# A change to a kernel

A Trainium2 kernel in Tile. Each change is traced through the code before it is run; then its result is given, and at the end why.

## The inputs

From the reference program:

~~~python
kernel_name = 'mk_pixart_seq_d1_seqx_r4_8f379d'
~~~

The reference program's inputs, by name, type and shape:

~~~text
x: float32 [8, 512, 256]
cond_1024: float32 [8, 256]
ctx_1024: float32 [8, 64, 256]
L0_xcond_ln_gamma: float32 [256]
L0_xcond_ln_beta: float32 [256]
L0_xcond_Wq: float32 [256, 256]
L0_xcond_Wk: float32 [256, 256]
L0_xcond_Wv: float32 [256, 256]
L0_xcond_router_W: float32 [768, 3]
L0_xcond_router_b: float32 [3]
L0_xcond_e_w1: float32 [3, 768, 512]
L0_xcond_e_b1: float32 [3, 512]
L0_xcond_e_w2: float32 [3, 512, 256]
L0_xcond_e_b2: float32 [3, 256]
L0_xcond_gate_w1: float32 [768, 256]
L0_xcond_gate_b1: float32 [256]
L0_xcond_gate_w2: float32 [256, 256]
L0_xcond_gate_b2: float32 [256]
L0_xcond_out_w: float32 [256, 256]
L0_xcond_out_b: float32 [256]
~~~

## The kernel

This version passes the check below. Parts that the changes do not touch are left out, as marked.

~~~python
from contextlib import ExitStack
import concourse.bass as bass
import concourse.tile as tile
from concourse import mybir
from concourse.masks import make_identity
from concourse._compat import with_exitstack
F32 = mybir.dt.float32
AF = mybir.ActivationFunctionType
ALU = mybir.AluOpType
AX = mybir.AxisListType
PSUM = bass.MemoryType.PSUM
@with_exitstack
# ... lines 13 to 36 left out
):
    nc = tc.nc
    P = 128
    B, T, H = x.shape
    CT = context.shape[1]
    E, C3, RH = e_w1.shape
    KH = H // P
    NT = T // P
    RC = RH // P
    NE = E * RC
# ... lines 47 to 49 left out
    ED = E - 1
# ... lines 51 to 53 left out
    const = ctx.enter_context(tc.tile_pool(name="const", bufs=1))
    dram = ctx.enter_context(tc.tile_pool(name="dram", bufs=2, space=bass.MemoryType.DRAM))
    setup = ctx.enter_context(tc.tile_pool(name="setup", bufs=2))
    xpool = ctx.enter_context(tc.tile_pool(name="xpool", bufs=2))
    npool = ctx.enter_context(tc.tile_pool(name="npool", bufs=2))
    work = ctx.enter_context(tc.tile_pool(name="work", bufs=2))
    hpool = ctx.enter_context(tc.tile_pool(name="hpool", bufs=1))
    psum = ctx.enter_context(tc.tile_pool(name="psum", bufs=1, space=PSUM))
    spare = []
    bank_of = {}
    def bank(i, name):
        ps = psum.tile([P, 512], F32, tag=f"b{i}", name=name)
        bank_of[ps.name] = i
        return ps
    def spares(*banks):
        spare[:] = banks
    def misc(name):
        spare.append(spare.pop(0))
        return bank(spare[-1], name)
# ... lines 73 to 82 left out
    TB = 32
    NH = T // 2
    NJ = NH // TB
# ... lines 86 to 92 left out
    def load_x(b):
        x_sb[b] = xpool.tile([P, NT, H], F32, tag="x", name=f"x_{b}")
        j, a = b // 2, b % 2
        if j == 0:
            rows = x[b].rearrange("(t p) d -> p t d", p=P)
# ... lines 98 to 102 left out
    def load_x_blocks(b):
        S["xb", b] = xpool.tile([P, KH, T], F32, tag="xb", name=f"xb_{b}")
# ... lines 105 to 109 left out
    NX = B * CT // P
# ... lines 111 to 125 left out
    rows = scr[:, P : 2 * P]
# ... lines 127 to 162 left out
    w1 = const.tile([P, 2 * KH, R0 + ED], F32, tag="w1", name="w1")
# ... lines 164 to 174 left out
        (a11, a12), (a21, a22) = a
# ... lines 176 to 205 left out
    vT = const.tile([P, KH, B * CT], F32, tag="vT", name="vT")
# ... lines 207 to 223 left out
    def wake(n):
        if not ps_wake:
            ps_wake.append(misc("ps_wake"))
# ... lines 227 to 229 left out
    def small_transposes():
        pt = either("pt_rows")
        nc.tensor.transpose(pt[:, :P], rows, ident)
        nc.vector.tensor_copy(cols, pt[:, :NR])
        nc.gpsimd.tensor_copy(b2T[:, :, :E], b2_c.rearrange("p e k -> p k e"))
        nc.vector.tensor_copy(
            condT[:, :, :B], pt[:, NR : NR + KH * B].rearrange("p (b k) -> p k b", k=KH)
        )
    def context_transposes(d):
        pt = either(f"pt_ctx_{d}").rearrange("p (k b t q) -> p k b t q", k=KH, b=B, t=NX // 2)
        for k in range(KH):
            for t in range(NX // 2):
                nc.tensor.transpose(
                    pt[:, k, :, t, :], ctx_sb[:, d * (NX // 2) + t, k : H : KH], ident
                )
        dst = ctxT.rearrange("p k (b h c) -> p (k b) h c", b=B, h=2)[:, :, d, :]
        src = pt.rearrange("p k b t q -> p (k b) (t q)")
        (nc.scalar.copy if d else nc.vector.tensor_copy)(dst, src)
    def transpose_weights(dst, w_sb, name, evacuate, in_order=False):
        pt = either(f"pt_{name}")
        for k in range(KH):
            for i in range(KH):
                nc.tensor.transpose(
                    pt[:, k * H + i * P : k * H + (i + 1) * P], w_sb[:, i, k * P : (k + 1) * P], ident
                )
        if in_order:
            dst = dst.rearrange("p k (q i) -> p k i q", i=KH)
            pt = pt.rearrange("p (k i q) -> p k i q", k=KH, i=KH)
        else:
            dst = dst.rearrange("p k n -> p (k n)")
        evacuate(dst, pt)
    def project(w_sb, src, evacuate, name, ms=range(KH), parts=1):
        def part(t, h):
            return t.rearrange("p (b h c) -> p b h c", b=B, h=parts)[:, :, h, :]
# ... lines 264 to 272 left out
    def keep_v(m, ps):
        nc.scalar.copy(vT[:, m, :], ps)
    def join_keys():
        ps = either("ps_kq").rearrange("p (m n) -> p m n", n=H)
# ... lines 277 to 282 left out
        nc.scalar.copy(wkqT, ps)
    def keep_m(m, ps):
        ps = ps.rearrange("p (b c) -> p b c", c=CT)
        first = m0[:, m * B : (m + 1) * B]
        nc.scalar.copy(first, ps[:, :, 0])
        nc.vector.tensor_tensor(
            mr[:, m, :, 1:], ps[:, :, 1:], first.unsqueeze(2).to_broadcast([P, B, CT - 1]), ALU.subtract
        )
    rbias = const.tile([P, NP, ED], F32, tag="rbias", name="rbias")
    def row_half(i):
        return slice(i * CT, (i + 1) * CT)
    rbd = dram.tile([2, NP, ED], F32, tag="rbd", name="rbd")
    def router_anchor():
        ps = either("ps_rb")
        for k in range(KH):
            nc.tensor.matmul(
                ps[:ED, :B], rwd[:, 2 * KH + k, :], condT[:, k, :B], start=(k == 0), stop=False
            )
        for k in range(KH):
            nc.tensor.matmul(
                ps[:ED, :B], rw2[:, k, :ED], beta_c[:, k : k + 1].to_broadcast([P, B]),
                start=False, stop=(k == KH - 1),
            )
        dst = rrow.rearrange("e (i j) -> e j i", i=2)
        src = ps[:ED, :B].rearrange("e (j i) -> e j i", i=2)
        nc.scalar.activation(dst, src, AF.Identity, bias=rb_c[:, 0:1])
    def store_router_anchor():
        nc.gpsimd.dma_start(rbd.rearrange("i j e -> e (i j)"), rrow)
    def load_router_column():
        nc.gpsimd.dma_start(
            rw_all.rearrange("p d e -> p (d e)"),
            router_W[:H, :].rearrange("d e -> (d e)").partition_broadcast(P),
        )
        nc.gpsimd.dma_start(gamma_all, ln_gamma.partition_broadcast(P))
    def router_column():
        nc.gpsimd.tensor_tensor(gg, rw_all[:, :, ED], rw_all[:, :, 0], ALU.subtract)
        nc.gpsimd.tensor_tensor(gg, gg, gamma_all, ALU.mult)
    def spread_router_bias():
        for i in range(2):
            nc.gpsimd.dma_start(
                rbias[row_half(i), :, :].rearrange("p j e -> p (j e)"),
                rbd[i].rearrange("j e -> (j e)").partition_broadcast(CT),
            )
    def store_router_rows(j):
        S["vrd", j] = dram.tile([2, ED, CT], F32, tag="vrd", name=f"vrd_{j}")
        for i in range(2):
            nc.gpsimd.dma_start(
                S["vrd", j][i].rearrange("e c -> c e"), S["vw", j][row_half(i), R0:]
            )
    def spread_router_rows(j):
        vrd = S.pop(("vrd", j))
        S["vr", j] = work.tile([P, ED, 2, TB], F32, tag="vr", name=f"vr_{j}", bufs=1)
        for i in range(2):
            nc.gpsimd.dma_start(
                S["vr", j][row_half(i), :, :, :].rearrange("p e g c -> p (e g c)"),
                vrd[i].rearrange("e c -> (e c)").partition_broadcast(CT),
            )
    abias = const.tile([P, NCH, B], F32, tag="abias", name="abias")
    ar = {}
    def anchor_rows(g):
        n = RC if g < E else KH
        ps = (either if g == E else misc)(f"ps_ar_{g}")[:, : n * QB]
# ... lines 345 to 353 left out
    def anchor_columns(g):
        n = RC if g < E else KH
        cs = slice(g * RC, g * RC + n)
        nc.vector.tensor_tensor(
            abias[:, cs, :],
            ar[g].rearrange("p (c b) -> p c b", b=QB)[:, :, :B],
            b1_c[:, cs].unsqueeze(2).to_broadcast([P, n, B]),
            ALU.add,
        )
    w2o = const.tile([P, NE, H], F32, tag="w2o", name="w2o")
    w2s = const.tile([P, 3, NE // 2, P], F32, tag="w2s", name="w2s")
# ... lines 365 to 367 left out
    ow_sb = const.tile([P, KH, H], F32, tag="ow_sb", name="ow_sb")
    gw2_sb = const.tile([P, KH, H], F32, tag="gw2_sb", name="gw2_sb")
    gw2s = const.tile([P, 3, P], F32, tag="gw2s", name="gw2s")
    w2 = {}
    def load_blocks(dst, src):
        for k in range(dst.shape[1]):
            for i in range(P // TB):
                lo = k * P + i * TB
                nc.sync.dma_start(
                    dst[i * TB : (i + 1) * TB, k, :].rearrange("r (j c) -> r j c", c=TB),
                    src[:, lo : lo + TB].rearrange("(j r) c -> r j c", r=TB),
                )
    def late_scratch():
        scr = scratch(1, 1, "scr_wa")
        wa[1], wa[2] = by_k(scr[:, :HK], RH), by_k(scr[:, HK:], RH)
        scr = scratch(0, 2, "scr_w2")
        w2[0], w2[1] = by_k(scr[:, :HK], RH), by_k(scr[:, HK:], RH)
        scr = scratch(1, 2, "scr_w2T")
        w2[2], w2["T"] = by_k(scr[:, :HK], RH), by_k(scr[:, HK:], RH)
    def load_second(e):
        load_blocks(w2[e], e_w2[e])
    def transpose_second(e):
        for k in range(KH):
            nc.vector.transpose(w2["T"][:, k, :], w2[e][:, k, :])
    def second_layer(e):
        w2T = w2["T"]
        for i in range(0, RC, 2):
            ps = misc(f"ps_w2o_{e}_{i}")
            for d in range(2):
                for k in range(KH):
                    nc.tensor.matmul(
                        ps[:, d * H : (d + 1) * H], w2T[:, k, (i + d) * P : (i + d + 1) * P], ow_sb[:, k, :],
# ... lines 400 to 402 left out
            nc.scalar.copy(w2o[:, c : c + 2, :].rearrange("p c n -> p (c n)"), ps)
# ... lines 404 to 410 left out
    def second_bias():
        ps = misc("ps_b2o")[:, : KH * QB]
# ... lines 413 to 422 left out
        for i in range(KH):
            nc.vector.tensor_scalar(
                b2o[:, i, 1:], b2o[:, i, 1:], b2o[:, i, 0:1], None, ALU.subtract
            )
        nc.vector.tensor_tensor(b2o[:, :, 0], b2o[:, :, 0], ob_c, ALU.add)
    S = {}
# ... lines 429 to 432 left out
    def statistics(b, t0, t1):
        j, i = b // 2, b % 2
        if b % 2 == 0 and t0 == 0:
            S["mv", j] = work.tile([P, 2, NT, nc.vector.BN_AGGR_DIM], F32, tag="mv", name=f"mv_{j}")
        for t in range(t0, t1):
            st = work.tile([P, nc.vector.BN_STATS_DIM], F32, tag="st", name=f"st_{b}_{t}")
# ... lines 439 to 441 left out
    def deviation(b):
        aggregate()
        j, i = b // 2, b % 2
        S["sd", b] = work.tile([P, NT], F32, tag="sd", name=f"sd_{b}")
        nc.scalar.activation(S["sd", b], S["mv", j][:, i, :, 1], AF.Sqrt, bias=eps_t)
    def normalize(b, t0=0, t1=NT):
        mv = S["mv", b // 2][:, b % 2]
        if t0 == 0:
            S["rstd", b] = work.tile([P, NT], F32, tag="rstd", name=f"rstd_{b}")
# ... lines 451 to 453 left out
        for t in range(t0, t1):
            nc.vector.tensor_scalar(
                xn[:, t, :], x_sb[b][:, t, :], mv[:, t, 0:1], rstd[:, t : t + 1], ALU.subtract, ALU.mult
            )
        S["xn", b] = xn
    def scale_x(dst, k, src, vector):
        if vector:
            nc.vector.tensor_scalar(
                dst, src, gamma_c[:, k : k + 1], beta_c[:, k : k + 1], ALU.mult, ALU.add
            )
        else:
            nc.scalar.activation(
                dst, src, AF.Identity, bias=beta_c[:, k : k + 1], scale=gamma_c[:, k : k + 1]
            )
    def transpose_x(b, banks):
        S["nxT", b] = npool.tile([P, KH, T], F32, tag="nxT", name=f"nxT_{b}")
        for k in range(KH):
            pt = banks[k](f"pt_x_{b}_{k}")
            for t in range(NT):
# ... lines 473 to 476 left out
    def logits(j):
        if ("lg", j) not in S:
            S["lg", j] = work.tile([P, E, NJ], F32, tag="lg", name=f"lg_{j}")
            nc.gpsimd.memset(S["lg", j][:, 0, :], 0.0)
        return S["lg", j]
    def router_part(b, t0=0, t1=NT):
        j, a = b // 2, b % 2
        lg = logits(j)
        junk = work.tile([P, H], F32, tag="pv", name=f"junk_{b}", bufs=1)
        sums = lg[:, 2, a * NT : (a + 1) * NT]
        if j == 0:
            sums = work.tile([P, NT], F32, tag="ls", name=f"ls_{b}")
        for t in range(t0, t1):
# ... lines 490 to 492 left out
        if j == 0:
            for h in range(2):
                for q in range(NT):
                    nc.gpsimd.tensor_copy(
                        lg[side(a, h), 2, q::NT], sums[q * TB : (q + 1) * TB, 2 * h : 2 * h + 2]
                    )
    def store_x(b):
        j, a = b // 2, b % 2
        if a == 0:
            S["xd", j] = dram.tile([2, T, H], F32, tag="xd", name=f"xd_{j}")
        for i, h in SIDES:
            nc.sync.dma_start(tile_rows(S["xd", j][i], a, h), S["xn", b][side(i, h), :, :])
    def regroup_x(b):
        xg = work.tile([P, KH, T], F32, tag="xg", name=f"xg_{b}", bufs=1)
        load_blocks(xg, S["xd", b // 2][b % 2])
        S["xg", b] = xg
    def transpose_blocks(b):
        xg = S.pop(("xg", b))
        nxT = npool.tile([P, KH, T], F32, tag="nxT", name=f"nxT_{b}")
# ... lines 512 to 515 left out
    def combine_x(j, engine, ts=range(4)):
        b11, b21, b12, b22 = (S["nxT", 2 * j + i][:, k, :] for i in range(2) for k in range(KH))
        if 0 in ts:
            S["T", j] = work.tile([P, 3, T], F32, tag="T", name=f"T_{j}", bufs=1)
        t1, t2, t4 = (S["T", j][:, i, :] for i in range(3))
        t3 = b12
        for i, (dst, p, q) in enumerate(((t1, b12, b11), (t2, b22, t1), (t3, b22, b12), (t4, b21, t2))):
            if i in ts:
                engine.tensor_tensor(dst, p, q, ALU.subtract)
    def scores(j):
        ps = misc(f"ps_s_{j}")
# ... lines 527 to 536 left out
        w = work.tile([P, 2, NJ, TB], F32, tag="w", name=f"w_{j}", bufs=1)
# ... lines 538 to 542 left out
        mx = work.tile([P, NJ], F32, tag="mx", name=f"mx_{j}")
        nc.vector.tensor_reduce(mx, tokens, AX.XY, ALU.max)
        sm = work.tile([P, NJ], F32, tag="sm", name=f"sm_{j}")
        S["sm", j] = sm
        if j == 0:
            nc.vector.tensor_tensor(w, w, by_token(mx), ALU.subtract)
            nc.scalar.activation(w, w, AF.Exp, scale=SCALE)
            return
        nmx = work.tile([P, NJ], F32, tag="nmx", name=f"nmx_{j}")
# ... lines 552 to 557 left out
    def sum_weights(j):
        nc.vector.tensor_reduce(
            S["sm", j], S["w", j].rearrange("p g j c -> p j g c"), AX.XY, ALU.add
        )
    def by_token(a):
        return a.unsqueeze(1).unsqueeze(3).to_broadcast([P, 2, NJ, TB])
    def softmax(j):
        w, sm = S["w", j], S.pop(("sm", j))
        rs = work.tile([P, NJ], F32, tag="rs", name=f"rs_{j}")
        nc.vector.reciprocal(rs, sm)
        nc.vector.tensor_tensor(w, w, by_token(rs), ALU.mult)
    def turn_weights(j):
        wT, w = work.tile([P, T], F32, tag="wT", name=f"wT_{j}", bufs=1), S["w", j]
        S["wT", j] = wT
        nc.vector.transpose(wT, w.rearrange("p g j c -> p (g j c)"))
        for i, h in SIDES:
            nc.vector.transpose(
                wT[side(i, 1 - h), h * NH : (h + 1) * NH],
                w[side(i, h), 1 - h, :, :].rearrange("p j c -> p (j c)"),
            )
    def router_logits(j):
        w, lg, vr = S["w", j], S["lg", j], S["vr", j]
        le = work.tile([P, ED, NJ], F32, tag="le", name=f"le_{j}")
        for e in range(ED):
            pv = work.tile([P, 2, NJ, TB], F32, tag="pv", name=f"pv_{j}_{e}", bufs=1)
            nc.vector.tensor_tensor(
                pv, w, vr[:, e, :, :].unsqueeze(2).to_broadcast([P, 2, NJ, TB]), ALU.mult
            )
            nc.vector.tensor_reduce(
                le[:, e, :], pv.rearrange("p g j c -> p j g c"), AX.XY, ALU.add
            )
        nc.vector.tensor_tensor(
            lg[:, 1:, :], lg[:, 1:, :], rbias[:, j, :].unsqueeze(2).to_broadcast([P, ED, NJ]), ALU.add
        )
        nc.vector.tensor_tensor(lg[:, 1:, :], le, lg[:, 1:, :], ALU.add)
        mx = work.tile([P, NJ], F32, tag="rmx", name=f"rmx_{j}")
        nc.vector.tensor_reduce(mx, lg.rearrange("p e j -> p j e"), AX.X, ALU.max)
        nc.vector.tensor_tensor(
            lg, lg, mx.unsqueeze(1).to_broadcast([P, E, NJ]), ALU.subtract
        )
    def router_exp(j):
        S["ex", j] = work.tile([P, E, NJ], F32, tag="ex", name=f"ex_{j}")
# ... lines 600 to 602 left out
    def router(j):
        ex = S.pop(("ex", j))
        sm = work.tile([P, NJ], F32, tag="rsm", name=f"rsm_{j}")
        nc.vector.tensor_reduce(sm, ex.rearrange("p e j -> p j e"), AX.X, ALU.add)
        rs = work.tile([P, NJ], F32, tag="rrs", name=f"rrs_{j}")
        nc.vector.reciprocal(rs, sm)
        nc.vector.tensor_tensor(
            pr[:, : E * NJ].rearrange("p (e j) -> p e j", j=NJ),
            ex, rs.unsqueeze(1).to_broadcast([P, E, NJ]), ALU.mult,
        )
    def spread_probabilities(j):
        n = E * NJ
        prT = work.tile([P, TB], F32, tag="prT", name=f"prT_{j}", bufs=1)
        nc.vector.transpose(prT, pr)
        pd = dram.tile([len(SIDES), E * NH], F32, tag="pd", name=f"pd_{j}")
        for q, (i, h) in enumerate(SIDES):
# ... lines 619 to 621 left out
        S["pb", j] = work.tile([P, 2, 2, E, NH], F32, tag="pb", name=f"pb_{j}", bufs=1)
# ... lines 623 to 627 left out
    def value_weights(j, g, copy=nc.scalar.copy, whole=True):
        if ("vw", j) not in S:
            S["vw", j] = work.tile([P, R0 + ED], F32, tag="vw", name=f"vw_{j}", bufs=1)
        n0, n1 = (g * RH, (g + 1) * RH) if g < E else (G0, R0 + ED)
        vw = S["vw", j][:, n0:n1]
        ps = misc(f"ps_vw_{j}_{g}")[:, : n1 - n0]
        for k in range(KH):
            nc.tensor.matmul(
                ps,
                vT[:, k, j * 2 * CT : (j + 1) * 2 * CT],
                w1[:, KH + k, n0:n1],
                start=(k == 0),
                stop=(k == KH - 1),
            )
# ... lines 642 to 651 stand in the diff
    U, Z, Y = {}, {}, {}
    last_half, finished = {}, {}
    def product(ps, lhsT, rhs, start=False):
        return nc.tensor.matmul(ps, lhsT, rhs, start=start, stop=True, skip_group_check=not start)
    def half_product(ps, lhsT, rhs, half, start=False):
        prior_half, prior = last_half.get(ps.name, (half, None))
        if prior_half == half or start:
            ins = product(ps, lhsT, rhs, start)
        else:
            tag = bank_of[ps.name]
            if tag not in finished:
                finished[tag] = [tc.alloc_semaphore(f"half_{tag}"), 0]
            finished[tag][1] += 1
            prior.then_inc(finished[tag][0])
            group = f"half_{tag}_{finished[tag][1]}"
            tc.add_to_no_dep_group(group, prior.ins)
            tc.no_tile_sem_insts.add(prior.ins.name)
            nc.tensor.wait_ge(*finished[tag])
            ins = product(ps, lhsT, rhs, start)
            tc.declare_fence(ins.ins, group=group)
        last_half[ps.name] = half, ins
    def read_bank(ps):
        last_half.pop(ps.name, None)
    def fresh(j, e):
        for n, y, z in zip(PAIRS[e], (4, 6), Z_BANKS[e]):
            Y[n], Z[n] = bank(y, f"ps_y_{j}_{n}"), bank(z, f"ps_z_{j}_{n}")
    def evidence(j, groups, W=None):
        todo = []
        for n, new in groups:
            c = 2 * GROUPS[n]
            for i, ps in ((0, Y[n] if new else U[n]), (1, Z[n])):
                todo.append((ps, i, c + (i if new else 1 - i), new))
        if W is not None:
            c = 2 * GROUPS[0]
            todo[:0] = [(Y[0], 0, c, False), (Z[0], 1, c, False)]
# ... lines 687 to 693 stand in the diff
        c = 2 * GROUPS[n] + d
        return S["h", i, c // RC][:, c % RC, :]
    def silu(j, n, i, d, src=None):
        c = 2 * GROUPS[n] + d
        h = chunk(n, i, d)
        nc.scalar.activation(
            h, h if src is None else src, AF.Silu, bias=abias[:, c, 2 * j + i : 2 * j + i + 1]
        )
    def add(n, i, d, part):
        h = chunk(n, i, d)
        nc.vector.tensor_tensor(h, h, part, ALU.add)
    def keep_part(n, i, d, part):
        nc.scalar.copy(chunk(n, i, d), part)
    def hidden(j, q, k, i):
        return S["h", i, 2 * q // RC][:, (2 * q + k) % RC, :]
    def nx_operands(j, n, which):
        q = GROUPS[n]
        c = 2 * q
        A, Bx, T_ = S["nxT", 2 * j], S["nxT", 2 * j + 1], S["T", j]
        def a(k, d):
            return w1[:, k, (c + d) * P : (c + d + 1) * P]
        dst, lhsT, rhs = {
            1: (U, a(0, 0), A[:, 0, :]),
            2: (Y, a(1, 0), A[:, 1, :]),
# ... lines 718 to 723 left out
        return dst[n], lhsT, rhs
    def nx_product(j, n, which, start=False):
        product(*nx_operands(j, n, which), start=start)
# ... lines 727 to 735 left out
    def weigh_chunk(j, m, i, d):
        q = GROUPS[m]
        if d is None:
            b12 = hidden(j, q, 0, 1)
            nc.vector.tensor_tensor(b12, b12, hidden(j, q, 0, 0), ALU.subtract)
# ... lines 741 to 743 left out
    def gate_layer(j, steps):
        n = 0
        for i in range(2):
            for k in range(KH):
                S["hg", i, k] = hpool.tile([P, T], F32, tag=f"hg{i}{k}", name=f"hg_{2 * j + i}_{k}")
        U[n], Z[n], Y[n] = (bank(i, f"ps_{u}_{j}_{n}") for i, u in ((0, "u"), (2, "z"), (3, "y")))
# ... lines 750 to 754 left out
        spares(7, 5)
        nx_product(j, n, 5, True)
        keep_part(n, 1, 1, Z[n])
        for step in steps.get("gate first", ()):
# ... lines 759 to 762 left out
        for step in steps.get("gate early", ()):
            step()
        nx_product(j, n, 3)
        for step in steps.get("gate", ()):
            step()
        nx_product(j, n, 7)
        add(n, 1, 1, U[n])
        for step in steps.get("gate end", ()):
# ... lines 771 to 773 left out
        W = bank(1, f"ps_w_{j}")
        fresh(j, 0)
        evidence(j, [(m, True) for m in PAIRS[0]], W=W)
        add(n, 0, 0, Y[n])
        add(n, 1, 0, Z[n])
        add(n, 1, 1, W)
        silu(j, n, 0, 0)
    def finish_groups(j, groups):
        for n in groups:
            silu(j, n, 0, 1, U[n])
            if n:
                add(n, 1, 0, Z[n])
# ... lines 786 to 788 left out
    def expert_layer(j, e, steps):
        a, b = PAIRS[e]
        def run(point):
            for step in steps.get((e, point), ()):
                step()
        if e:
            finish_groups(j, PAIRS[e - 1])
        run("S")
        for i in range(2):
            S["h", i, e] = h_tile(i, e, f"h_{2 * j + i}_{e}")
        U[a] = bank(3, f"ps_u_{j}_{a}")
# ... lines 800 to 803 left out
        U[b] = bank(1, f"ps_u_{j}_{b}")
# ... lines 805 to 811 left out
        if e > 1 or e and j:
            weigh(j, 4)
            run("W")
            weigh(j, 1)
        spares(*Z_BANKS[1 - e % 2])
        nx_product(j, a, 2)
        add(a, 0, 0, Y[a])
        nx_product(j, a, 5)
        keep_part(a, 1, 1, Z[a])
        run("A")
# ... lines 822 to 827 left out
        add(b, 0, 0, Y[b])
# ... lines 829 to 831 left out
        spares(*Z_BANKS[1 - e % 2], 4, 6)
        run("B")
        for n in (a, b):
            nx_product(j, n, 7)
            add(n, 1, 1, U[n])
        for n in (a, b):
            weigh_early(n)
        run("C")
        if e:
            weigh(j, 6 if j or e > 1 else 10)
        for n in (a, b):
            silu(j, n, 1, 1)
            weigh_rest(n)
        for n in (a, b):
            nx_product(j, n, 3)
        run("D")
        for n in (a, b):
            nx_product(j, n, 4)
        if e + 1 < E:
            fresh(j, e + 1)
# ... lines 852 to 857 stand in the diff
        "P1.1 Z.1 | w11.0 s00.0 s11.0",
        "P4.0 Z.2 | st0.0",
        "U.0 P1.1 | st0.1 st0.2",
        "P5.2 Z.0 | k00.1 st0.3",
        "P1.2 P4.0 | k11.2 a10.0",
        "P2.3 P5.1 | st1.0 s10.0 st1.1 s01.0",
        "Y.2 P1.2 | st1.2",
        "P2.1 V.2 | st1.3 k00.2 g0 dev",
        "P6.1 P2.2 | g1",
        "P1.3 P3.2 | a00.2",
        "P6.2 P6.1 | g2 g3",
        "P3.2 P1.3 | k10.1 nm0.0",
        "Y.1 P5.3 | nm0.1 k00.3 nm0.2",
        "P5.1 Z.3 | nm0.3 xd0 s00.2 nm1.0 nm1.1",
        "Y.3 P6.2 | k11.1 nm1.2 nm1.3 xd1 xb0 xg xb1",
        "P7.1 P2.1 | w00.2 k10.2 lg0.0",
        "P5.3 P2.3 | a10.2",
        "P6.3 P7.1 | a00.1 s10.2 a00.3 k11.3",
        "P7.2 V.1 | a11.1 s00.1",
        "P1.4 P6.3 | w10.2 s00.3 w00.1",
        "Y.4 P7.2 | s11.1 w00.3 k10.3",
        "P1.6 P1.4 | a11.2",
        "U.1 P3.3 | w11.1 s11.2 lg0.1 k00.4",
        "P4.1 V.3 | w11.2",
        "U.2 P1.6 | lg0.2 lg0.3",
        "P4.2 P4.1 | lg1.0 k00.6 lg1.1",
        "P6.4 P3.1 | s01.1 lg1.2 lg1.3",
        "P7.3 P4.2 | w01.1",
        "P3.1 P6.4 | df.2 s01.2",
        "P6.6 P7.3 | w01.2 k10.4 a10.1",
        "P3.3 P5.6 | a11.3 s10.1",
        "P1.5 P6.6 | a10.3 s11.3 w10.1",
        "P7.4 Z.6 | s10.3 w11.3 k10.6",
        "P2.4 P1.5 | w10.3",
        "P4.3 P5.5 | df.1 k00.5 df.3",
        "U.3 P2.4 |",
        "P5.6 Z.5 | a00.4",
        "P6.5 P4.3 | s00.4 k11.6 w00.4",
        "P7.6 Z.4 | s01.3",
        "P5.5 P6.5 | w01.3",
        "P2.5 P7.6 | k10.5 k11.5",
        "Y.5 P3.6 | a11.6",
        "Y.6 P7.4 | s11.6 w11.6",
        "P7.5 P5.4 |",
        "P4.6 V.5 |",
        "P5.4 P7.5 |",
        "U.6 P3.5 | k11.4 a11.5",
        "P2.6 V.6 | a11.4 s11.5 s11.4 w11.5",
        "P3.5 P2.5 | w11.4",
        "P4.5 V.4 | a10.5",
        "U.5 P2.6 | a00.5 s10.5 s00.5",
        "U.4 P3.4 | w10.5 a00.6",
        "P4.4 P4.5 | w00.5 s00.6",
        "P3.6 P4.6 | df.5 s01.5 w00.6",
        "P3.4 P4.4 | s01.6 a10.6",
# ... lines 913 to 923 left out
    def half_layers(j):
        W = {}
        banks_of = {"U": U, "V": Z, "Y": Y, "Z": Z, "W": W}
        def target(kind, n):
            role = kind[0] if kind[0] != "P" else nx_role(kind)
            dst = banks_of[role]
            key = f"{'Z' if role == 'V' else role}.{n}"
            fresh_ = (n or role == "W") and (j, key) not in opened
            if fresh_:
                opened.add((j, key))
                dst[n] = bank(HOME[key], f"ps_{key[0].lower()}_{j}_{n}")
            return dst, fresh_
        def nx_role(kind):
            return {"2": "Y", "3": "Z", "5": "Z"}.get(kind[1], "U")
        def half(token, k):
            kind, n = token.split(".")
            n = int(n)
            dst, start = target(kind, n)
            rows = row_half(k)
            if kind[0] == "P":
                ps, lhsT, rhs = nx_operands(j, n, int(kind[1]))
                half_product(ps, lhsT[rows, :], rhs[rows, :], k, start)
# ... lines 946 to 952 stand in the diff
            "vw": lambda: value_differences(j, 1),
            "r": lambda: (router(j), spread_probabilities(j)),
            "xb0": lambda: load_x_blocks(2 * j),
            "xb1": lambda: load_x_blocks(2 * j + 1),
            **{f"g{n}": lambda n=n: gate_differences(j, (n,)) for n in range(4)},
        }
        ahead = {
            "dev": lambda: [deviation(b0 + i) for i in range(2)],
            "xd0": lambda: store_x(b0),
            "xd1": lambda: store_x(b0 + 1),
            "xg": lambda: regroup_x(b0),
        }
        by_tile = {"st": statistics, "nm": normalize, "lg": router_part}
        def step(token):
# ... lines 967 to 969 left out
            if token in ahead or token[:2] in by_tile:
                if j + 1 == NP:
                    return
                if token in ahead:
                    ahead[token]()
                    return
                i, t = int(token[2]), int(token[4])
                by_tile[token[:2]](b0 + i, t, t + 1)
# ... lines 978 to 988 left out
            elif kind == "w11" and not n:
                add(n, 1, 1, W[0])
                read_bank(W[0])
            elif kind[0] == "w":
                weigh_chunk(j, n, i, d)
            elif kind[0] == "a":
                part = {(0, 0): Y, (1, 1): U, (1, 0): Z}[i, d][n]
                add(n, i, d, part)
                read_bank(part)
            elif kind == "s01":
# ... lines 999 to 1006 left out
        for slot in SLOTS:
            products, steps = slot.split("|")
            for k, token in enumerate(products.split()):
                half(token, k)
# ... lines 1011 to 1014 left out
    def gate_differences(j, steps=range(4)):
        (b11, b12), (b21, b22) = [[S["hg", i, k] for i in range(2)] for k in range(2)]
        if 0 in steps:
            gate_sums[j] = [
                work.tile([P, T], F32, tag=tag, name=f"g_{name}_{j}", bufs=n)
                for name, tag, n in (("t2", "r21", 1), ("t3", "yb", 2), ("t4", "yb", 2))
            ]
        t2, t3, t4 = gate_sums[j]
        todo = ((b12, b12, b11), (t2, b22, b12), (t3, t2, b11), (t4, b21, t2))
        for n in steps:
            dst, p, m = todo[n]
            nc.vector.tensor_tensor(dst, p, m, ALU.subtract)
    def outputs(j, steps):
        last = j == NP - 1
        def run(point):
            for step in steps.get(point, ()):
                step()
# ... lines 1032 to 1034 left out
        def scratch_x(tag):
            return work.tile([P, T], F32, tag=tag, name=f"g_{tag}_{j}", bufs=1)
        def gate(k, i, src, part=None):
            if part is not None:
                nc.vector.tensor_tensor(hg[k][i], src, part, ALU.add)
                src = hg[k][i]
            nc.scalar.activation(hg[k][i], src, AF.Sigmoid, bias=gb2_c[:, k : k + 1])
        t2, t3, t4 = gate_sums.pop(j)
        g1, g2, g22 = scratch_x("r11"), scratch_x("r12"), scratch_x("r22")
        u, z, y = (bank(i, f"ps_g{n}_{j}") for n, i in (("u", 0), ("z", 2), ("y", 4)))
        product(u, gw[0][0], b11, start=True)
        product(z, gw2s[:, S1, :], b12, start=True)
# ... lines 1047 to 1050 left out
        nc.scalar.copy(g1, u)
        nc.scalar.copy(g22, z)
        spares(6, 7, 4)
        product(y, gw[0][1], b21, start=True)
        product(u, gw2s[:, S2, :], t2)
        nc.scalar.copy(g2, u)
        finish_silu()
        gate(0, 0, g1, y)
        product(z, gw2s[:, S4, :], b22)
        gate(0, 1, g2, z)
        product(u, gw[1][0], t3)
        gate(1, 1, g22, u)
        run("begin")
        weigh_last()
        run("gate")
        NQ = NE // 2
# ... lines 1067 to 1074 stand in the diff
        def subtract(dst, other):
            (k, i), (k2, i2), (k3, i3) = dst, *other
            for e in range(E):
                d, p, m = (
                    S["h", ii, e].rearrange("p (q k) t -> p q k t", k=2)[:, :, kk, :]
                    for kk, ii in ((k, i), (k2, i2), (k3, i3))
                )
                nc.vector.tensor_tensor(d, p, m, ALU.subtract)
        def bias_sum(role, i, row):
            r = work.tile([P, T], F32, tag=role, name=f"{role}_{j}", bufs=1)
            nc.scalar.activation(
                by_side(r), pb[:, row, :, 1, :], AF.Identity, bias=b2o[:, i, 0:1],
                scale=b2o[:, i, 1:2],
            )
            for e in range(2, E):
                nc.vector.scalar_tensor_tensor(
                    by_side(r), pb[:, row, :, e, :], b2o[:, i, e : e + 1], by_side(r), ALU.mult, ALU.add
                )
            return r
        def keep(r, ps):
            nc.vector.tensor_tensor(r, r, ps, ALU.add)
        def store(yb, i, row, ts, queues):
            rows_out = out[2 * j + row, ts, :].rearrange("(j r) c -> r j c", r=TB)
            for m in range(P // TB):
                lo = i * P + m * TB
                queues[m % len(queues)].dma_start(
                    rows_out[:, :, lo : lo + TB],
                    yb[m * TB : (m + 1) * TB, ts].rearrange("r (j c) -> r j c", c=TB),
                )
        def finish(r, ps, i, row):
            yb = work.tile([P, T], F32, tag="yb", name=f"yb_{2 * j + row}_{i}")
            nc.vector.tensor_tensor(r, r, ps, ALU.add)
            nc.vector.tensor_tensor(r, r, S["hg", row, i], ALU.mult)
            nc.vector.transpose(yb, r)
            nc.gpsimd.tensor_tensor(yb, yb, S["xb", 2 * j + row][:, i, :], ALU.add)
            store(yb, i, row, slice(0, T), (nc.sync,))
        def finish_early(r, i, row):
            xb = S["xb", 2 * j + row][:, i, :]
            yb = work.tile([P, T], F32, tag="yb", name=f"yb_{2 * j + row}_{i}")
            nc.vector.transpose(yb, xb)
            nc.vector.tensor_tensor(r, r, S["hg", row, i], ALU.mult)
            nc.vector.tensor_tensor(r, r, yb, ALU.add)
# ... lines 1117 to 1120 left out
        def finish_late(r, ps, i, row):
            g = gated(ps, i, row, slice(0, T))
            nc.vector.tensor_tensor(r, r, g, ALU.add)
            nc.vector.transpose(g, r)
            store(g, i, row, slice(0, T), (nc.sync,))
        r11, r22, r12, r21 = (
            bias_sum(f"r{i + 1}{row + 1}", i, row) for i, row in ((0, 0), (1, 1), (0, 1), (1, 0))
        )
        ug = u
        u, y, z = (bank(i, f"ps_{n}2_{j}") for i, n in ((1, "u"), (3, "y"), (5, "z")))
        experts(u, lambda q: a(q, 0, 0), 0, 0, start=True)
        product(ug, gw[1][1], t4)
        gate(1, 0, ug)
        keep(r11, u)
        run("P1")
        experts(z, combo(S1), 0, 1, start=True)
        subtract((0, 1), ((1, 1), (0, 1)))
        keep(r22, z)
        subtract((0, 0), ((0, 1), (0, 0)))
        run("P5")
        experts(u, combo(S2), 0, 1)
# ... lines 1142 to 1148 stand in the diff
            experts(u, lambda q: a(q, 1, 0), 0, 0)
            finish(r22, u, 1, 1)
            run("P7")
            experts(z, combo(S4), 1, 1)
            finish(r12, z, 0, 1)
            run("P3")
            experts(u, lambda q: a(q, 1, 1), 0, 1)
            finish(r21, u, 1, 0)
            run("P4")
            return
        def turn_rest(r):
            rest = work.tile([P, 2, NT, P], F32, tag="xg", name="rest", bufs=1)
            for n, part in enumerate((S["hg", 0, 0], r)):
                pt = misc(f"pt_rest_{n}")
                for t in range(NT):
                    ts = slice(t * P, (t + 1) * P)
                    nc.tensor.transpose(pt[:, ts], part[:, ts], ident)
                nc.scalar.copy(rest[:, n, :, :].rearrange("p t c -> p (t c)"), pt)
            return rest
        def token_experts(ps, t):
            for q in range(NQ):
                product(ps, hidden(j, q, 1, 0)[:, t * P : (t + 1) * P], a(q, 0, 1), start=q == 0)
        def finish_rows(y, rest, ps, t, queue):
            nc.vector.tensor_tensor(y, ps, rest[:, 0, t, :], ALU.mult)
            nc.vector.tensor_tensor(y, y, rest[:, 1, t, :], ALU.add)
            queue.dma_start(out[2 * j, t * P : (t + 1) * P, :P], y)
        subtract((0, 1), ((1, 0), (0, 1)))
        experts(z, combo(S4), 1, 1)
        finish_early(r11, 0, 0)
        finish_early(r21, 1, 0)
        finish(r12, z, 0, 1)
        experts(u, lambda q: a(q, 1, 0), 0, 0)
        finish(r22, u, 1, 1)
        rest = turn_rest(r11)
        experts(u, lambda q: a(q, 1, 1), 0, 1)
        tokens = [bank(b, f"ps_tokens_{b}")[:, :P] for b in (2, 0, 5, 3)]
        for t in range(NT):
            token_experts(tokens[t], t)
        finish_late(r21, u, 1, 0)
        y = work.tile([P, NT, P], F32, tag="yb", name="y_rows")
        for t in range(NT):
            finish_rows(y[:, t, :], rest, tokens[t], t, nc.sync if t % 2 else nc.scalar)
    with tc.manual_schedule(engines=None):
# ... lines 1192 to 1196 left out
        for d in range(2):
            half = slice(d * NX // 2, (d + 1) * NX // 2)
            nc.sync.dma_start(ctx_sb[:, half, :], ctx_rows[:, half, :])
        nc.sync.dma_start(wv_sb, pairs_of(Wv))
        load_table(AF.Sqrt)
        load_x(0)
        load_x(1)
# ... lines 1204 to 1210 left out
        transpose_weights(wqT, wq_sb, "wq", nc.scalar.copy, True)
# ... lines 1212 to 1215 left out
        statistics(0, 0, NT)
# ... lines 1217 to 1219 left out
        statistics(1, 0, NT)
# ... lines 1221 to 1226 left out
        transpose_x(0, (misc, misc))
        load_router_column()
        value_weights(0, E)
        transpose_x(1, (misc, either))
# ... lines 1231 to 1236 left out
        combine_x(0, nc.vector, (0, 1))
        scores(0)
        anchor_rows(0)
        combine_x(0, nc.gpsimd, (2,))
        router_column()
        spread_router_bias()
        combine_weights(0)
        spread_router_rows(0)
        sum_weights(0)
        softmax(0)
        turn_weights(0)
        late_scratch()
        load_anchor(1)
        load_anchor(2)
        nc.sync.dma_start(ow_sb, rows_of(out_w))
        nc.sync.dma_start(gw2_sb, rows_of(gate_w2))
        load_second(0)
        for j in range(NP):
            within, between = {}, {}
# ... lines 1256 to 1261 stand in the diff
                put(within, "gate", load_table, AF.Silu)
                put(within, (0, "S"), combine_x, 0, nc.vector, (3,))
                put(within, (0, "S"), value_differences, 0, 1)
                put(within, (0, "S"), router_part, 0)
                put(within, (0, "A"), router_part, 1)
                put(within, (0, "A"), load_x, 2)
                put(within, (0, "A"), load_x, 3)
                put(within, (0, "B"), combine_weights, 1)
                put(within, (0, "B"), combine_weights, 2)
                put(within, (0, "B"), combine_gate)
                put(within, (0, "A"), router_logits, 0)
                put(within, (0, "A"), load_second, 1)
                put(within, (0, "C"), transpose_second, 0)
                put(within, (0, "C"), value_weights, 0, 2)
                put(within, (0, "C"), anchor_rows, 1)
                put(within, (0, "C"), anchor_columns, 1)
                put(within, (0, "C"), anchor_rows, 2)
                put(within, (0, "C"), second_bias)
                put(within, (0, "C"), router_exp, 0)
                put(within, (0, "D"), router, 0)
                put(within, (0, "C"), load_second, 2)
                put(within, (0, "D"), second_layer, 0)
                put(within, (0, "D"), spread_probabilities, 0)
                put(within, (0, "D"), combine_second, 0)
                put(within, (1, "A"), transpose_second, 1)
                put(within, (1, "B"), second_layer, 1)
                put(within, (1, "B"), combine_second, 1)
                put(within, (1, "C"), transpose_second, 2)
# ... lines 1290 to 1306 stand in the diff
                    for b in (b0, b1):
                        put(within, (1, "S"), deviation, b)
                    for b in (b0, b1):
                        put(within, (1, "S"), normalize, b)
                        put(within, (1, "S"), store_x, b)
                    put(within, (1, "C"), regroup_x, b0)
                    put(within, (1, "B"), router_part, b0)
                    put(within, (1, "B"), router_part, b1)
                put(between, "begin", transpose_blocks, b0)
                put(between, "gate", regroup_x, b1)
                put(between, "begin", value_weights, j + 1, E)
# ... lines 1318 to 1331 stand in the diff
            else:
                for e in range(E):
                    expert_layer(j, e, within)
            outputs(j, between)
_INS = ["x", "cond_1024", "ctx_1024"] + [
    "L0_xcond_" + n
    for n in (
        "ln_gamma", "ln_beta", "Wq", "Wk", "Wv", "router_W", "router_b", "e_w1", "e_b1", "e_w2",
        "e_b2", "gate_w1", "gate_b1", "gate_w2", "gate_b2", "out_w", "out_b",
    )
]
_OUTS = [((8, 512, 256), "float32")]
def kernel(**inputs):
    import numpy as _np
    import concourse.bacc as _bacc
# ... lines 1347 to 1355 left out
    for i, (shape, dtype) in enumerate(_OUTS):
# ... lines 1357 to 1363 left out
~~~

## The check

Each version is built for the chip and then run in the instruction-level simulator with its race detector on. The run must end, and the outputs must be finite and agree with the reference within bounds. A version can fail by a data race, a semaphore race, a deadlock, NaN or inf, wrong values, a read of memory that it has not written, or a refusal by the build. The simulator fills memory that was never written with NaN and refuses most reads of bytes that still belong to an earlier tile. Tile gives a tile its slot at its first write; tiles of one tag take their slots in the order in which the code first writes them, while other ready work may be reordered; a deadlock over slots is found when the kernel is built. The race detector takes semaphore waits and drains, with what follows from them, as order. Queue order serves between TensorE's matmuls and transposes, except in the row-tile case below; on another engine it does not order a compute instruction's write after an earlier compute instruction's read, whatever the distance. It also counts as data races, when nothing orders them, two engines on one PSUM bank and 32-partition quadrant, reads included; two matmuls from different row tiles of one tiling mode into one bank and quadrant; and two Pool instructions in which different Q7 cores both read or both write the same 16 partitions, the cores being counted from each operand's start partition. A wait on an engine's compute instruction covers its earlier compute instructions. Most reads of SBUF or PSUM bytes last written under another tensor's name are refused, padding included.

## Change 1, to the kernel above

~~~diff
--- before.py
+++ after.py
@@ -642,10 +642,143 @@
         copy(vw, ps)
         if whole and g < E:
             value_differences(j, g)
+    def values(j, c=0):
+        return S["vw", j] if j < 2 or c >= NE else w1[:, KH + j - 2, :]
     def value_differences(j, g):
-        odd = S["vw", j][CT:, g * RH : (g + 1) * RH]
+        odd = values(j)[CT:, g * RH : (g + 1) * RH]
         odd = odd.rearrange("p (q i c) -> p q i c", i=2, c=P)
         nc.vector.tensor_tensor(odd[:, :, 0, :], odd[:, :, 0, :], odd[:, :, 1, :], ALU.subtract)
+    V = {}
+    def values_together(e, point):
+        pool_add = lambda dst, a, b: nc.gpsimd.tensor_tensor(dst, a, b, ALU.add)
+        pool_sub = lambda dst, a, b: nc.gpsimd.tensor_tensor(dst, a, b, ALU.subtract)
+        def v(j, k):
+            return vT[:, k, j * P : (j + 1) * P]
+        def w(k, g):
+            return w1[:, KH + k, g * RH : (g + 1) * RH]
+        def out(g):
+            return S["vw", 1][:, g * RH : (g + 1) * RH]
+        def home(tag, *names):
+            t = work.tile([P, T], F32, tag=tag, name=f"v_{names[0]}", bufs=2 if tag == "yb" else 1)
+            n = len(names)
+            for m, name in enumerate(names):
+                V[name] = t[:, m * (T // n) : (m + 1) * (T // n)]
+            return t
+        def chain(c, n):
+            V[c] = bank(n, f"ps_v{c}")
+        def add_product(c, lhsT, rhs, start=False):
+            product(V[c], lhsT, rhs, start=start)
+        def single(c, lhsT, rhs, dst):
+            ps = misc(f"ps_v{c}")
+            product(ps, lhsT, rhs, start=True)
+            nc.scalar.copy(dst, ps)
+        def read(c, dst, sign=1):
+            if sign > 0:
+                nc.scalar.copy(dst, V[c])
+            else:
+                nc.scalar.mul(dst, V[c], -1.0)
+        at = e, point
+        if at == (1, "S"):
+            home("yb", "F1")
+            home("r11", "F3")
+            pairs = home("w", "a9", "a1", "a11", "a7").rearrange("p (n c) -> p n c", c=P)
+            home("yb", "na4", "na2", "a5", "a3")
+            home("r21", "G1")
+            t = xpool.tile([P, KH, T], F32, tag="xb", name="v_t")
+            V["t5"], V["t21"] = t[:, 0, :], t[:, 1, :]
+            t = xpool.tile([P, KH, T], F32, tag="xb", name="v_u")
+            V["t6"], V["t22"] = t[:, 0, :], t[:, 1, :]
+            home("r12", "t1")
+            home("r22", "t31")
+            pool_add(V["F1"], w(1, 0), w(1, 1))
+            pool_add(V["F3"], V["F1"], w(0, 0))
+            every = vT[:, :, P:].rearrange("p k (n c) -> p k n c", c=P)
+            pool_sub(pairs[:, :3, :], every[:, 0, :, :], every[:, 1, :, :])
+            pool_sub(V["na4"], v(2, 1), v(3, 1))
+            pool_sub(V["na2"], V["na4"], v(2, 0))
+            pool_sub(V["a3"], V["a1"], V["a11"])
+            pool_add(V["a11"], V["a9"], V["a11"])
+            pool_add(V["a5"], v(1, 1), v(2, 1))
+            pool_add(V["G1"], w(0, 0), w(1, 0))
+            pool_add(V["a7"], v(1, 1), v(2, 0))
+        elif at == (1, "A"):
+            chain("c1", 5)
+            spares(7)
+            add_product("c1", v(3, 1), w(1, 1), True)
+            read("c1", w(1, 1))
+        elif at == (1, "B"):
+            spares(7, 4, 6)
+            add_product("c1", V["na2"], V["F3"])
+            read("c1", V["t21"])
+            pool_add(V["F3"], V["F3"], w(0, 1))
+        elif at == (1, "C"):
+            add_product("c1", V["a1"], V["F1"])
+            read("c1", V["t1"], -1)
+            single("c6", V["a5"], w(1, 2), V["t6"])
+            t = xpool.tile([P, NT, H], F32, tag="x", name="v_x2").rearrange("p t d -> p (t d)")
+            V["F5"], V["Fb"] = t[:, :T], t[:, T:]
+            t = xpool.tile([P, NT, H], F32, tag="x", name="v_x3").rearrange("p t d -> p (t d)")
+            V["G3"], V["G2"] = t[:, :T], t[:, T:]
+            pool_add(V["G2"], w(1, 0), w(1, 2))
+            pool_add(V["G3"], w(0, 0), w(0, 2))
+        elif at == (1, "D"):
+            single("c5", V["na4"], V["G1"], V["t5"])
+            add_product("c1", V["a3"], w(0, 0))
+            read("c1", w(1, 0), -1)
+            pool_add(V["F5"], V["F3"], w(0, 2))
+            pool_sub(V["t21"], V["t21"], V["t5"])
+            pool_add(w(0, 0), V["t1"], V["t5"])
+            pool_add(V["Fb"], V["G2"], V["G3"])
+            t = home("pv", "na8", "na6", "nv2", "na10").rearrange("p (n c) -> p n c", c=P)
+            ahead = vT[:, 0, 2 * P :].rearrange("p (n c) -> p n c", c=P)
+            nc.scalar.mul(t[:, 2:, :], ahead, -1.0)
+            pool_sub(t[:, :2, :], t[:, 2:, :], v(1, 0).unsqueeze(1).to_broadcast([P, 2, P]))
+            pool_sub(V["na10"], V["na10"], V["a9"])
+        elif at == (2, "C"):
+            chain("c3", 6)
+            add_product("c3", V["nv2"], V["F3"], True)
+            read("c3", V["t31"])
+            pool_sub(V["t21"], V["t21"], V["t31"])
+        elif at == (2, "D"):
+            add_product("c3", V["a7"], V["F5"])
+            read("c3", V["t22"])
+            pool_add(V["F5"], V["F5"], w(1, 2))
+            pool_add(V["t22"], V["t22"], V["t6"])
+        elif at == (2, "E"):
+            t = work.tile([P, 3, T], F32, tag="T", name="v_T", bufs=1)
+            V["t33"], V["t4"], V["G5"] = (t[:, n, :] for n in range(3))
+            add_product("c3", V["na8"], w(0, 2))
+            read("c3", V["t33"])
+            pool_add(V["G5"], V["Fb"], w(0, 1))
+            pool_add(V["G3"], V["G3"], w(0, 1))
+        elif at == (E, "begin"):
+            spares(4)
+            chain("c2", 6)
+            add_product("c2", v(1, 1), V["F5"], True)
+            read("c2", out(2))
+            chain("c4", 7)
+            add_product("c4", v(3, 0), w(0, 1), True)
+            read("c4", V["t4"])
+            pool_sub(w(0, 2), V["t22"], out(2))
+            pool_sub(out(2), out(2), V["t33"])
+            pool_add(w(1, 1), w(1, 1), V["t4"])
+            nc.gpsimd.tensor_copy(w(0, 1), V["t21"])
+        elif at == (E, "P1"):
+            add_product("c2", V["na6"], V["Fb"])
+            read("c2", out(1))
+            add_product("c4", V["na10"], V["G5"])
+            read("c4", V["t4"])
+            pool_sub(out(0), V["t33"], out(1))
+            pool_sub(out(1), out(1), V["t4"])
+        elif at == (E, "P5"):
+            spares(4, 6)
+            add_product("c4", V["a9"], V["G3"])
+            read("c4", V["t33"])
+            pool_add(out(0), out(0), V["t33"])
+        elif at == (E, "P6"):
+            add_product("c4", V["a11"], V["G2"])
+            read("c4", w(1, 2), -1)
+            pool_sub(w(1, 2), w(1, 2), w(1, 0))
     GROUPS = (NE // 2, *range(NE // 2))
     PAIRS = [(1 + 2 * e, 2 + 2 * e) for e in range(E)]
     Z_BANKS = ((5, 7), (0, 2), (5, 7))
@@ -687,7 +820,7 @@
             todo[4:4] = [(U[0], 0, c + 1, False), (W, 1, c + 1, True)]
         for ps, i, c, start in todo:
             half = slice(i * CT, (i + 1) * CT)
-            product(ps, S["vw", j][half, c * P : (c + 1) * P], S["wT", j][half, :], start=start)
+            product(ps, values(j, c)[half, c * P : (c + 1) * P], S["wT", j][half, :], start=start)
     def chunk(n, i, d):
         if n == 0:
             return S["hg", i, d]
@@ -852,6 +985,7 @@
             evidence(j, [(m, False) for m in (a, b)] + [(m, True) for m in PAIRS[e + 1]])
         else:
             evidence(j, [(m, False) for m in (a, b)])
+        run("E")
     SLOTS = (
         "Y.0 W.0 | vw",
         "P2.2 P5.2 | r a00.0",
@@ -946,7 +1080,7 @@
                 return
             c = 2 * GROUPS[n] + (k if kind in ("Y", "Z") and n else 1 - k if n else kind in ("U", "W"))
             half_product(
-                dst[n], S["vw", j][rows, c * P : (c + 1) * P], S["wT", j][rows, :], k, start
+                dst[n], values(j, c)[rows, c * P : (c + 1) * P], S["wT", j][rows, :], k, start
             )
         b0 = 2 * j + 2
         simple = {
@@ -1067,8 +1201,10 @@
         pb = S["pb", j]
         def a(q, i, k):
             return w2o[:, 2 * q + k, i * P : (i + 1) * P]
-        def experts(ps, lhs, k, i, start=False):
+        def experts(ps, lhs, k, i, start=False, point=None):
             for q in range(NQ):
+                if point is not None and q == NQ // 2:
+                    run(point)
                 product(ps, lhs(q), hidden(j, q, k, i), start=start and q == 0)
         def combo(s):
             return lambda q: w2s[:, s, q, :]
@@ -1142,7 +1278,7 @@
         keep(r12, u)
         run("P6")
         if j + 1 < NP:
-            experts(y, lambda q: a(q, 0, 1), 1, 0, start=True)
+            experts(y, lambda q: a(q, 0, 1), 1, 0, start=True, point="P2 half")
             finish(r11, y, 0, 0)
             run("P2")
             subtract((0, 1), ((1, 0), (0, 1)))
@@ -1256,6 +1392,9 @@
             def put(where, n, step, *args):
                 where.setdefault(n, []).append(lambda: step(*args))
             if j == 0:
+                for e, points in enumerate(("", "SABCD", "CDE")):
+                    for point in points:
+                        put(within, (e, point), values_together, e, point)
                 put(within, "gate first", value_weights, 0, 0, nc.scalar.copy, False)
                 put(within, "gate early", value_differences, 0, 0)
                 put(within, "gate early", value_weights, 0, 1, nc.scalar.copy, False)
@@ -1290,17 +1429,16 @@
                 put(within, (1, "C"), anchor_columns, 2)
                 put(within, (1, "D"), second_layer, 2)
                 put(within, (1, "D"), combine_second, 2)
-            if j:
-                put(within, "gate", value_weights, j, 1, nc.scalar.copy, False)
-            else:
-                put(within, (1, "C"), load_x_blocks, 0)
+            if j == 0:
                 put(within, (2, "A"), gate_differences, 0)
-                put(within, (2, "C"), load_x_blocks, 1)
             if j + 1 < NP:
                 b0, b1 = 2 * j + 2, 2 * j + 3
                 if j + 2 < NP:
-                    put(between, "begin", load_x, b0 + 2)
-                    put(between, "begin", load_x, b1 + 2)
+                    put(between, "begin" if j else "P2", load_x, b0 + 2)
+                    put(between, "begin" if j else "P2", load_x, b1 + 2)
+                if j == 0:
+                    put(between, "P1", load_x_blocks, 0)
+                    put(between, "P1", load_x_blocks, 1)
                 if j == 0:
                     for b in (b0, b1):
                         put(within, (0, "D"), statistics, b, 0, NT)
@@ -1318,14 +1456,21 @@
                 put(between, "begin", store_router_rows, j + 1)
                 put(between, "begin", spread_router_rows, j + 1)
                 put(between, "P5", transpose_blocks, b1)
-                put(between, "P6", value_weights, j + 1, 2)
-                put(between, "P2", scores, j + 1)
-                put(between, "P2", combine_x, j + 1, nc.gpsimd)
+                put(between, "P2 half", scores, j + 1)
+                put(between, "P2 half", combine_x, j + 1, nc.gpsimd)
                 put(between, "P7", softmax, j + 1)
-                put(between, "P7", value_weights, j + 1, 0)
+                put(between, "P7", turn_weights, j + 1)
                 put(between, "P7", router_logits, j + 1)
-                put(between, "P3", turn_weights, j + 1)
+                if j:
+                    put(between, "P5", value_differences, j + 1, 0)
+                    put(between, "P3", value_differences, j + 1, 2)
+                else:
+                    put(between, "P7", value_differences, 1, 0)
+                    put(between, "P3", value_differences, 1, 2)
                 put(between, "P3", router_exp, j + 1)
+            if j == 0:
+                for point in ("begin", "P1", "P5", "P6"):
+                    put(between, point, values_together, E, point)
             gate_layer(j, within)
             if j:
                 half_layers(j)
~~~

### Trace

**Step 1. Hunks, in order.**
- `values(j, c)`: evidence reads `S["vw", j]` for j < 2 or c >= NE, else plane `w1[:, KH + j - 2, :]`. `value_differences` follows it.
- `values_together`: a shared product of three 128-row value blocks with six weight blocks. It uses tags yb, r11, r12, r21, r22, w, pv, T, x, xb and banks 5, 6, 7, and overwrites `w1` planes KH and KH+1.
- `evidence` and `half_layers` read through `values`.
- `expert_layer` gains `run("E")`.
- `experts` gains a mid-loop `run(point)`.
- The schedule: per-pair `value_weights` for g = 0, 1, 2 are dropped for j >= 1. `load_x(4)`, `load_x(5)`, the xb loads, `scores`, `combine_x` and `turn_weights` move.

**Step 2. Shapes.** SLOTS names groups 0 to 6, so NE = 12, and with E = 3, RC = 4 and RH = 512 = T. B*CT = 512 gives four blocks of `vT`, and `every` takes three. `home` with four names gives 128 columns each, so every lhsT is [128,128], every rhs is [128,512] and each product fills one bank. No shape disagrees.

**Step 3. Is the algebra right?** Write A1..A3 for `v(1..3, 0)`, D1..D3 for `v(1..3, 1)`, b0..b2 for `w(0, g)` and c0..c2 for `w(1, g)`.
- Bank c1: D3c1 + (D2-D3-A2)(b0+c0+c1) + (A2-D2)(c0+c1) + (A2-D2-A3+D3)b0 = -(A3b0+D3c0). The negated read puts row 3, g 0 in `w(1, 0)`.
- t1+t5: b0 has coefficient -(D2-D3-A2)+(D2-D3) = A2, c0 has D2, c1 cancels. Row 2, g 0 is right.
- t21 - t5 - t31, with t31 = -A2(b0+b1+c0+c1), leaves A2b1+D2c1.
- t22 = A2b2+D2c2+D1·(all six). Subtracting `out(2)` = D1·(all six) gives row 2, g 2.
- t33 = D1(all but c2) - A1b2, so `out(2)` - t33 = D1c2+A1b2.
- `out(1)`: D1·(six) - (A3+A1)Fb - A3b1 + (A3+A1-D1)(Fb+b1) = D1c1+A1b1.
- `out(0)`, after the P5 addition of -A3Fb-(A1-D1)(c0+c2): A1b0+D1c0.
- P6: the negated c4 is A3(b0+b2)+D3(c0+c2). Subtracting `w(1, 0)` leaves row 3, g 2.
- `w(1, 1)` = D3c1 + A3b1.

All nine blocks come out right.

**Step 4. Is an input weight block overwritten too early?** `read("c1", w(1, 1))` at (1,"A") destroys c1, yet F1 took it at (1,"S") and no later line uses raw c1. `w(1, 0)` falls at (1,"D"), after G1, G2 and F1. `w(0, 0)` falls after `add_product("c1", V["a3"], w(0, 0))` and after G3's first sum. `w(0, 2)` falls at begin, after (2,"E") read it, and `w(0, 1)` after c4's first product. `w(1, 2)` falls last, at P6. Pair 0's `value_weights` end at (0,"C"). The later `value_weights(j+1, E)` reads the gate and router columns, beyond E*RH by its use with `g < E` ranges (G0's own line is left out).

**Step 5. Does c1 hold bank 5 alone?** In layer 1 Z is in banks 0 and 2, and `spares(*Z_BANKS[0])` would offer 5 and 7. `spares(7)` comes at (1,"A"). The reset before `run("B")` offers 5 again, but `values_together` was put first and sets `spares(7, 4, 6)`. Layer 0's Z in bank 5 was read by `finish_groups`. `fresh(j, 2)` asks for bank 5 only after `run("D")`, where c1's last read stands. Accumulating after a ScalarE read is sound: the PSUM page of the Trainium skill says only TensorE changes the written-bits, and no other start touches that bank.

**Step 6. Can `misc` ask for bank 6 while c3 holds it?** c3 opens at (2,"C") and the spare list still includes 6, so a `misc` call before (2,"E") would wait on a release behind itself. For j = 0 the printed list gives layer 2 only `gate_differences` at "A" and the new points. `single` appears only in layer 1. No `misc` call falls in the interval. Y[6], the earlier owner, is read by `add(b, 0, 0, Y[b])` before "B".

**Step 7. Banks 6 and 7 in the outputs.** `spares(6, 7, 4)` serves `value_weights(1, E)`, which precedes `values_together(E, "begin")` in the list. That then sets `spares(4)` and takes 6 and 7. The gate's bank 4 was read before begin. u, y, z sit in 1, 3, 5. c2 ends at P1, so P5's `spares(4, 6)` is free to offer 6; c4 ends at P6. Lines of `transpose_blocks` are left out; at P5 a `misc` there would see only bank 4.

**Step 8. Slots of borrowed tags, first to last use.**
- w: pair 0's weights are last read at (0,"A"); a9 and a11 live to P5 and P6; `scores(1)` writes w at "P2 half", after `run("P6")`.
- pv: written at (1,"D"), after `router_part` at (1,"B"); last read at P1; next owner at P7.
- T: v_T is first written at (2,"E"), after layer 2's products; the next is `combine_x(1)` at "P2 half", and P5 is the last use.
- yb: F1 ends at (1,"C") and the na4 tile at (1,"D"); `gate_differences` comes at (2,"A"). G1 in r21 also ends at (1,"D").
- r11, r12, r22 end by (2,"C").
- x: v_x3 is first written before v_x2, because G2 precedes F5. Both wait on x_2 and x_3, whose printed users end at (1,"B"). `load_x(4)` follows at "P2", after P6's G2.
- xb: t21 and t22 end at begin; the loads come at P1, before `finish(r11, y, 0, 0)`.

No writer waits on a reader that comes behind it.

**Step 9. Are all values written before use?** `S["vw", 1]` exists because `value_weights(1, E)` precedes the new begin step. `out(0)` is finished at P5 and differenced at P7; `out(2)` is finished at begin and differenced at P3; `out(1)` is finished at P1 and differenced by SLOTS token `vw`. For pairs 2 and 3, g 0 and g 2 are differenced at P5 and P3 of the preceding outputs, g 1 by `vw`. The gate chunks have c = 12 and 13, so `c >= NE` sends them to the written part of `S["vw", j]`. The unwritten columns of vw_2 and vw_3 are not read in any printed line.

**Step 10. Moved steps.** `scores` at "P2 half" needs both transposes, made at begin and P5. Its bank differs from y's bank 3, so the open sum survives. `combine_x` still follows `scores`. `turn_weights` follows `softmax` and the old wT is finished.

**Step 11. Legality.** Every Pool operand is SBUF, consistent with the GPSIMD page's ban on PSUM. All Pool operands in `values_together` start at partition 0, so there each core keeps its 16 partitions. PSUM is read by ScalarE only in the new code. Its reads and later TensorE writes share tracked tiles, which Tile orders. The differences on `w1` have both inputs starting at partition 64, one quadrant. No tag grows.

**Step 12. Weighing.** No fault was found. The riskiest new access is c3 in bank 6, still listed as spare; the printed schedule closes it, since layer 2 from "C" to "E" has no `misc` call. Remaining doubt lies in left-out lines such as `transpose_blocks`. The forecast is a pass.

Verdict before the run: it passes the check (chance of passing: 83 in 100).

### Result

The version passed the check.

## Why change 1 passed

A near version deadlocked:

~~~text
DeadlockException: Deadlock detected!
Tile ps_w2o_1_0_754 (needed by I-755, InstMatmult from kernel.py::398) is waiting for a slot of tag 'b5' of pool 'psum' (bufs=1); all of that tag's slots are held by ps_vc1_741.
Tile xg_3_1002 (needed by I-1003, InstDMACopy from kernel.py::376) is waiting for a slot of tag 'xg' of pool 'work' (bufs=1); all of that tag's slots are held by xg_2_801.
If the tiles on a line above must be live at the same time, raise bufs= for their tag or give some of them another tag.
  line 1503, in kernel: with _tile.TileContext(nc) as tc:
~~~

From that version to this one:

~~~diff
--- before.py
+++ after.py
@@ -1393,4 +1393,7 @@
                 where.setdefault(n, []).append(lambda: step(*args))
             if j == 0:
+                for e, points in enumerate(("", "SABCD", "CDE")):
+                    for point in points:
+                        put(within, (e, point), values_together, e, point)
                 put(within, "gate first", value_weights, 0, 0, nc.scalar.copy, False)
                 put(within, "gate early", value_differences, 0, 0)
@@ -1429,6 +1432,4 @@
             if j == 0:
                 put(within, (2, "A"), gate_differences, 0)
-                for e, point in ((1, "S"), (1, "A"), (1, "B"), (1, "C"), (1, "D"), (2, "A"), (2, "C"), (2, "D"), (2, "E")):
-                    put(within, (e, point), values_together, e, point)
             if j + 1 < NP:
                 b0, b1 = 2 * j + 2, 2 * j + 3
~~~

The easiest place to break was bank 5 in layer 1. `chain("c1", 5)` opens it at (1, "A"), and its last read is `read("c1", w(1, 0), -1)` at (1, "D"). In between, `spares(*Z_BANKS[1 - e % 2], 4, 6)` with e = 1 makes the list 5, 7, 4, 6 just before `run("B")`, so the first `misc` call there would take bank 5.

This version puts the expert-layer calls of `values_together` ahead of every other step of pair 0 at the same point. Its `spares(7, 4, 6)` therefore runs at (1, "B") before `second_layer(1)`, whose `misc` calls then take 7 and 4.

In the near version these puts came after that of `second_layer(1)`. `second_layer(1)` drew bank 5 first: the message has `ps_w2o_1_0_754` waiting for tag `b5`, held by `ps_vc1_741`. The release needs c1's products and reads at "B", "C" and "D", which the code writes after that request, so with bufs=1 neither can go on. The rule, from the code and the message, is that under `tc.manual_schedule` a tag with bufs=1 cannot grant its slot while its holder's remaining uses lie behind the request on the same engine.

The second line, `xg_3_1002` held by `xg_2_801`, is likely a consequence: xg_2's reader `transpose_blocks` comes later still, at "begin".

On a chip. No chip run of this version is shown, and a pass in the simulator leaves that open.

The trace in hindsight. The forecast was right. Step 5 decided it: it saw that the reset before `run("B")` offers 5 again and that "`values_together` was put first and sets `spares(7, 4, 6)`", which is exactly what the near version lacked. The nine block identities of step 3, recomputed, hold, and so do the bank lists of steps 5 to 7. No step's conclusion is false, but step 6 overstates one thing: the reset before `run("B")` with e = 2 makes the list 0, 2, 4, 6, so only a fourth `misc` call, not any call, would ask for bank 6. Steps 4 and 7 leaned on left-out lines: G0 and lines of `transpose_blocks`. The pass settles both for the simulator, along with the borrowed slots of step 8.

To carry over. When a PSUM accumulation stays open across schedule points while a rotating spare list serves other work, follow that list through each reset and check that the step which removes the held bank runs before the first `misc` call at that point.
